# Reordered DMA issue on the sync queue, x normalised one group further ahead on GpSimd, and interleaved ScalarE copies in the pipelined group loop

A Trainium2 kernel in raw Bass, reviewed for correctness before it was run.

## The reference

~~~python
import numpy as np
import jax
import jax.numpy as jnp
def _softmax(x, axis=-1):
    return jax.nn.softmax(x, axis=axis)
def _gelu(x):
    return jax.nn.gelu(x, approximate=True)
def _silu(x):
    return jax.nn.silu(x)
def _sigmoid(x):
    return jax.nn.sigmoid(x)
def _layernorm(x, axis=-1, eps=1e-05):
    m = jnp.mean(x, axis=axis, keepdims=True)
    v = jnp.var(x, axis=axis, keepdims=True)
    return (x - m) / jnp.sqrt(v + eps)
def _scatter_add(tgt, idx, src, axis=0):
    return tgt.at[idx].add(src)
def _segment_sum(src, seg, n):
    return jax.ops.segment_sum(src, seg, n)
kernel_name = 'mk_prb_d1_jaxref_r8_35386a'
def setup_inputs(seed: int=0):
    np.random.seed(seed)
    _w = jnp.asarray
    def _L0_attn_setup():
        import jax, jax.numpy as jnp
        import numpy as np
        B, T, V = (4, 512, 128)
        NB = 64
        C = 32
        key = jax.random.key(seed)
        ks = jax.random.split(key, 8)
        return {'x': jax.random.normal(ks[0], (B, T, V), dtype=jnp.float32), 'basis': jax.random.normal(ks[1], (V, 2 * NB), dtype=jnp.float32), 'q_coeffs': jax.random.normal(ks[2], (C, 2 * NB), dtype=jnp.float32) * 0.02, 'k_coeffs': jax.random.normal(ks[3], (C, 2 * NB), dtype=jnp.float32) * 0.02, 'v_coeffs': jax.random.normal(ks[4], (C, 2 * NB), dtype=jnp.float32) * 0.02, 'o_coeffs': jax.random.normal(ks[5], (C, 2 * NB), dtype=jnp.float32) * 0.02, 'decay_logit': jnp.float32(3.0), 'out_scale': jnp.float32(0.1)}
    _L0_attn_in = _L0_attn_setup()
    def _L0_ffn_setup():
        import jax, jax.numpy as jnp
        import numpy as np
        B, S, H, I, E, K = (4, 256, 128, 512, 4, 2)
        def _layer_norm(h, g, b, eps=1e-05):
            mu = h.mean(-1, keepdims=True)
            var = ((h - mu) ** 2).mean(-1, keepdims=True)
            return (h - mu) * jax.lax.rsqrt(var + eps) * g + b
        key = jax.random.key(seed)
        ks = jax.random.split(key, 24)
        rn = lambda k, shape, s=0.02: jax.random.normal(k, shape, dtype=jnp.float32) * s
        z = lambda shape: jnp.zeros(shape, jnp.float32)
        o = lambda shape: jnp.ones(shape, jnp.float32)
        return {'x': rn(ks[0], (B, S, H), 1.0), 'router_w': rn(ks[1], (H, E)), 'router_b': z((E,)), 'load_balancer': o((E,)), 'sw_w1': rn(ks[2], (H, I)), 'sw_w3': rn(ks[3], (H, I)), 'sw_w2': rn(ks[4], (I, H)), 'me_eq_w': rn(ks[5], (H, H)), 'me_eq_b': z((H,)), 'me_wv': rn(ks[6], (H, H)), 'me_bv': z((H,)), 'me_wo': rn(ks[7], (H, H)), 'me_bo': z((H,)), 'me_c1w': rn(ks[8], (H, 2 * H)), 'me_c1b': z((2 * H,)), 'me_c2w': rn(ks[9], (2 * H, H)), 'me_c2b': z((H,)), 'ce_syn_w': rn(ks[10], (H, H)), 'ce_syn_b': z((H,)), 'ce_wv': rn(ks[11], (H, H)), 'ce_bv': z((H,)), 'ce_wo': rn(ks[12], (H, H)), 'ce_bo': z((H,)), 'ce_n1g': o((H,)), 'ce_n1b': z((H,)), 'ce_f1w': rn(ks[13], (H, 2 * H)), 'ce_f1b': z((2 * H,)), 'ce_f2w': rn(ks[14], (2 * H, H)), 'ce_f2b': z((H,)), 'ce_n2g': o((H,)), 'ce_n2b': z((H,)), 'ce_gen_w': rn(ks[15], (H, H)), 'ce_gen_b': z((H,)), 'ml_w1': rn(ks[16], (H, I)), 'ml_b1': z((I,)), 'ml_w2': rn(ks[17], (I, H)), 'ml_b2': z((H,))}
    _L0_ffn_in = _L0_ffn_setup()
    _d = {'L0_attn_x': _L0_attn_in['x'], 'L0_attn_basis': _L0_attn_in['basis'], 'L0_attn_q_coeffs': _L0_attn_in['q_coeffs'], 'L0_attn_k_coeffs': _L0_attn_in['k_coeffs'], 'L0_attn_v_coeffs': _L0_attn_in['v_coeffs'], 'L0_attn_o_coeffs': _L0_attn_in['o_coeffs'], 'L0_attn_decay_logit': _L0_attn_in['decay_logit'], 'L0_attn_out_scale': _L0_attn_in['out_scale'], 'L0_ffn_router_w': _L0_ffn_in['router_w'], 'L0_ffn_router_b': _L0_ffn_in['router_b'], 'L0_ffn_load_balancer': _L0_ffn_in['load_balancer'], 'L0_ffn_sw_w1': _L0_ffn_in['sw_w1'], 'L0_ffn_sw_w3': _L0_ffn_in['sw_w3'], 'L0_ffn_sw_w2': _L0_ffn_in['sw_w2'], 'L0_ffn_me_eq_w': _L0_ffn_in['me_eq_w'], 'L0_ffn_me_eq_b': _L0_ffn_in['me_eq_b'], 'L0_ffn_me_wv': _L0_ffn_in['me_wv'], 'L0_ffn_me_bv': _L0_ffn_in['me_bv'], 'L0_ffn_me_wo': _L0_ffn_in['me_wo'], 'L0_ffn_me_bo': _L0_ffn_in['me_bo'], 'L0_ffn_me_c1w': _L0_ffn_in['me_c1w'], 'L0_ffn_me_c1b': _L0_ffn_in['me_c1b'], 'L0_ffn_me_c2w': _L0_ffn_in['me_c2w'], 'L0_ffn_me_c2b': _L0_ffn_in['me_c2b'], 'L0_ffn_ce_syn_w': _L0_ffn_in['ce_syn_w'], 'L0_ffn_ce_syn_b': _L0_ffn_in['ce_syn_b'], 'L0_ffn_ce_wv': _L0_ffn_in['ce_wv'], 'L0_ffn_ce_bv': _L0_ffn_in['ce_bv'], 'L0_ffn_ce_wo': _L0_ffn_in['ce_wo'], 'L0_ffn_ce_bo': _L0_ffn_in['ce_bo'], 'L0_ffn_ce_n1g': _L0_ffn_in['ce_n1g'], 'L0_ffn_ce_n1b': _L0_ffn_in['ce_n1b'], 'L0_ffn_ce_f1w': _L0_ffn_in['ce_f1w'], 'L0_ffn_ce_f1b': _L0_ffn_in['ce_f1b'], 'L0_ffn_ce_f2w': _L0_ffn_in['ce_f2w'], 'L0_ffn_ce_f2b': _L0_ffn_in['ce_f2b'], 'L0_ffn_ce_n2g': _L0_ffn_in['ce_n2g'], 'L0_ffn_ce_n2b': _L0_ffn_in['ce_n2b'], 'L0_ffn_ce_gen_w': _L0_ffn_in['ce_gen_w'], 'L0_ffn_ce_gen_b': _L0_ffn_in['ce_gen_b'], 'L0_ffn_ml_w1': _L0_ffn_in['ml_w1'], 'L0_ffn_ml_b1': _L0_ffn_in['ml_b1'], 'L0_ffn_ml_w2': _L0_ffn_in['ml_w2'], 'L0_ffn_ml_b2': _L0_ffn_in['ml_b2']}
    _x0 = _d['L0_attn_x']
    _d['L0_attn_x'] = jax.random.normal(jax.random.fold_in(jax.random.key(seed), 1), (16, 512, 128), dtype=_x0.dtype)
    del _x0
    return _d
def reference(L0_attn_x, L0_attn_basis, L0_attn_q_coeffs, L0_attn_k_coeffs, L0_attn_v_coeffs, L0_attn_o_coeffs, L0_attn_decay_logit, L0_attn_out_scale, L0_ffn_router_w, L0_ffn_router_b, L0_ffn_load_balancer, L0_ffn_sw_w1, L0_ffn_sw_w3, L0_ffn_sw_w2, L0_ffn_me_eq_w, L0_ffn_me_eq_b, L0_ffn_me_wv, L0_ffn_me_bv, L0_ffn_me_wo, L0_ffn_me_bo, L0_ffn_me_c1w, L0_ffn_me_c1b, L0_ffn_me_c2w, L0_ffn_me_c2b, L0_ffn_ce_syn_w, L0_ffn_ce_syn_b, L0_ffn_ce_wv, L0_ffn_ce_bv, L0_ffn_ce_wo, L0_ffn_ce_bo, L0_ffn_ce_n1g, L0_ffn_ce_n1b, L0_ffn_ce_f1w, L0_ffn_ce_f1b, L0_ffn_ce_f2w, L0_ffn_ce_f2b, L0_ffn_ce_n2g, L0_ffn_ce_n2b, L0_ffn_ce_gen_w, L0_ffn_ce_gen_b, L0_ffn_ml_w1, L0_ffn_ml_b1, L0_ffn_ml_w2, L0_ffn_ml_b2):
    def _L0_attn_ref(x, basis, q_coeffs, k_coeffs, v_coeffs, o_coeffs, decay_logit, out_scale):
        import jax, jax.numpy as jnp
        import numpy as np
        B, T, V = (4, 512, 128)
        NB = 64
        C = 32
        q_w = basis @ q_coeffs.T
        k_w = basis @ k_coeffs.T
        v_w = basis @ v_coeffs.T
        o_w = basis @ o_coeffs.T
        queries = x @ q_w
        keys = x @ k_w
        values = x @ v_w
        scores = jnp.einsum('btc,bsc->bts', queries, keys)
        decay = jax.nn.sigmoid(decay_logit)
        t = x.shape[1]
        pos = jnp.arange(t)
        diff = pos[None, :] - pos[:, None]
        causal = (diff > 0).astype(x.dtype)
        decay_weights = decay ** jnp.maximum(diff - 1, 0).astype(x.dtype) * causal
        scores = scores * decay_weights[None]
        retrieved = jnp.einsum('bts,bsc->btc', scores, values)
        return retrieved @ o_w.T * out_scale
    def _L0_ffn_ref(x, router_w, router_b, load_balancer, sw_w1, sw_w3, sw_w2, me_eq_w, me_eq_b, me_wv, me_bv, me_wo, me_bo, me_c1w, me_c1b, me_c2w, me_c2b, ce_syn_w, ce_syn_b, ce_wv, ce_bv, ce_wo, ce_bo, ce_n1g, ce_n1b, ce_f1w, ce_f1b, ce_f2w, ce_f2b, ce_n2g, ce_n2b, ce_gen_w, ce_gen_b, ml_w1, ml_b1, ml_w2, ml_b2):
        import jax, jax.numpy as jnp
        import numpy as np
        B, S, H, I, E, K = (4, 256, 128, 512, 4, 2)
        def _layer_norm(h, g, b, eps=1e-05):
            mu = h.mean(-1, keepdims=True)
            var = ((h - mu) ** 2).mean(-1, keepdims=True)
            return (h - mu) * jax.lax.rsqrt(var + eps) * g + b
        logits = jnp.einsum('bsh,he->bse', x, router_w) + router_b + load_balancer
        rw, sel = jax.lax.top_k(logits, K)
        rw = jax.nn.softmax(rw, axis=-1)
        e0 = jax.nn.silu(x @ sw_w1) * (x @ sw_w3) @ sw_w2
        eq = x @ me_eq_w + me_eq_b
        sym = (eq @ me_wv + me_bv) @ me_wo + me_bo
        e1 = jax.nn.gelu(sym @ me_c1w + me_c1b, approximate=False) @ me_c2w + me_c2b
        syn = x @ ce_syn_w + ce_syn_b
        attn = (syn @ ce_wv + ce_bv) @ ce_wo + ce_bo
        h2 = _layer_norm(syn + attn, ce_n1g, ce_n1b)
        ff = jax.nn.relu(h2 @ ce_f1w + ce_f1b) @ ce_f2w + ce_f2b
        h2 = _layer_norm(h2 + ff, ce_n2g, ce_n2b)
        e2 = h2 @ ce_gen_w + ce_gen_b
        e3 = jax.nn.gelu(x @ ml_w1 + ml_b1, approximate=False) @ ml_w2 + ml_b2
        stack = jnp.stack([e0, e1, e2, e3], axis=2)
        gathered = jnp.take_along_axis(stack, sel[..., None], axis=2)
        return (rw[..., None] * gathered).sum(axis=2)
    x = L0_attn_x
    xn = _layernorm(x, axis=-1)
    x = x + _L0_attn_ref(xn, L0_attn_basis, L0_attn_q_coeffs, L0_attn_k_coeffs, L0_attn_v_coeffs, L0_attn_o_coeffs, L0_attn_decay_logit, L0_attn_out_scale) + _L0_ffn_ref(xn, L0_ffn_router_w, L0_ffn_router_b, L0_ffn_load_balancer, L0_ffn_sw_w1, L0_ffn_sw_w3, L0_ffn_sw_w2, L0_ffn_me_eq_w, L0_ffn_me_eq_b, L0_ffn_me_wv, L0_ffn_me_bv, L0_ffn_me_wo, L0_ffn_me_bo, L0_ffn_me_c1w, L0_ffn_me_c1b, L0_ffn_me_c2w, L0_ffn_me_c2b, L0_ffn_ce_syn_w, L0_ffn_ce_syn_b, L0_ffn_ce_wv, L0_ffn_ce_bv, L0_ffn_ce_wo, L0_ffn_ce_bo, L0_ffn_ce_n1g, L0_ffn_ce_n1b, L0_ffn_ce_f1w, L0_ffn_ce_f1b, L0_ffn_ce_f2w, L0_ffn_ce_f2b, L0_ffn_ce_n2g, L0_ffn_ce_n2b, L0_ffn_ce_gen_w, L0_ffn_ce_gen_b, L0_ffn_ml_w1, L0_ffn_ml_b1, L0_ffn_ml_w2, L0_ffn_ml_b2)
    return x
_drawn_inputs = setup_inputs
def setup_inputs(seed=0):
    import zlib
    import numpy as np
    out = dict(_drawn_inputs(seed))
    spreads = {'L0_ffn_router_b': (0.0, 0.8),
     'L0_ffn_load_balancer': (1.0, 0.6),
     'L0_ffn_me_eq_b': (0.0, 0.8),
     'L0_ffn_me_bv': (0.0, 0.8),
     'L0_ffn_me_bo': (0.0, 2.0),
     'L0_ffn_me_c1b': (0.0, 2.0),
     'L0_ffn_me_c2b': (0.0, 2.0),
     'L0_ffn_ce_syn_b': (0.0, 2.0),
     'L0_ffn_ce_bv': (0.0, 2.0),
     'L0_ffn_ce_bo': (0.0, 2.0),
     'L0_ffn_ce_n1g': (1.0, 0.6),
     'L0_ffn_ce_n1b': (0.0, 2.0),
     'L0_ffn_ce_f1b': (0.0, 2.0),
     'L0_ffn_ce_f2b': (0.0, 2.0),
     'L0_ffn_ce_n2g': (1.0, 0.6),
     'L0_ffn_ce_n2b': (0.0, 2.0),
     'L0_ffn_ce_gen_b': (0.0, 2.0),
     'L0_ffn_ml_b1': (0.0, 2.0),
     'L0_ffn_ml_b2': (0.0, 2.0)}
    factors = {'L0_ffn_router_w': 8.0,
     'L0_ffn_sw_w1': 8.0,
     'L0_ffn_sw_w3': 8.0,
     'L0_ffn_sw_w2': 8.0,
     'L0_ffn_me_eq_w': 8.0,
     'L0_ffn_me_wv': 8.0,
     'L0_ffn_me_wo': 8.0,
     'L0_ffn_me_c1w': 8.0,
     'L0_ffn_me_c2w': 8.0,
     'L0_ffn_ce_syn_w': 49.815,
     'L0_ffn_ce_wv': 47.562,
     'L0_ffn_ce_wo': 46.484,
     'L0_ffn_ce_f1w': 45.824,
     'L0_ffn_ce_f2w': 34.381,
     'L0_ffn_ce_gen_w': 26.579,
     'L0_ffn_ml_w1': 8.0,
     'L0_ffn_ml_w2': 8.0}
    for name, (base, spread) in spreads.items():
        noise = np.random.default_rng([zlib.crc32(name.encode()), seed]).standard_normal(out[name].shape)
        drawn = base * np.exp(spread * noise) if base else spread * noise
        out[name] = jnp.asarray(drawn.astype(out[name].dtype))
    for name, factor in factors.items():
        out[name] = (out[name] * factor).astype(out[name].dtype)
    return out
~~~

## The kernel before

This version passed the check below.

Parts that the change does not touch are left out, as marked.

~~~python
from contextlib import ExitStack
import concourse.bass as bass
from concourse import mybir
F32 = mybir.dt.float32
F32R = mybir.dt.float32r
I32 = mybir.dt.int32
ALU = mybir.AluOpType
ACT = mybir.ActivationFunctionType
AX = mybir.AxisListType
P = 128
GROUPS = 16
T = 512
NT = T // P
PAIRS = GROUPS // 2
C = 32
E = 4
I = 512
EPS = 1e-5
DMA_INC = 16
LOADS = [
    [("ce_x0", P + 1), ("ce_wv", P), ("ce_wo", P)],
    [("basisT", P), ("qkT", 4 * C), ("vcT", C), ("ocT", C), ("router", E)],
# ... lines 23 to 27 left out
COL, LOAD_OF, SPAN = {}, {}, []
# ... lines 29 to 36 left out
WCOLS = _at
VECS = ["me_bv", "me_bo", "me_c1b0", "me_c1b1", "ce_bv", "ce_bo", "n1g", "n1b", "f1b0", "f1b1", "f2b",
        "n2g", "n2b", "ml_b10", "ml_b11", "ml_b12", "ml_b13", "ml_b2"]
ROWS = {"gen_b": (0, P), "router_b": (P, E), "balancer": (P + E, E), "decay_logit": (P + 2 * E, 1),
        "out_scale": (P + 2 * E + 1, 1), "me_c2b": (P + 2 * E + 2, P)}
RCOLS = 2 * (P + E + 1)
# ... lines 43 to 47 left out
SCOLS = _at
WEIGHT_SPLITS = [(SPLIT["w1"], "sw_w1", 2 * I), (SPLIT["ml"], "ml_w1", I + 2 * P), (SPLIT["f2"], "f2w", 2 * P + I + 2 * P)]
FIRST_SPLITS = 2
EX_BANK = {0: 0, 1: 0, 2: 1, 3: 1}
LOGW = P + E
TOKW = LOGW + 3 * C
B = 32
BEHIND = NT - 1
SWAPS = P // B
ZEROTH = BEHIND * P - 1
DIAGONALS = ZEROTH + 1 + 2 * P
UNITS = ["tok0", "tok1", "tok2", "tok3", "a0", "b0", "c0", "c1", "c2", "c3", "st",
         "a1", "b1", "sc", "f1_0", "f1_1", "a2", "b2", "a3", "b3", "e3", "f2", "m0", "m1"]
NU = len(UNITS)
BANKS = 4
assert 2 * NU % BANKS == 0
class Group:
    def __init__(self, pair, off):
        self.pair, self.off = pair, off
        self.par = off % 2
    def next(self):
        return Group(self.pair, self.off + 1)
    def prev(self):
        return Group(self.pair, self.off - 1)
    def count(self, per, n):
        return self.pair * (2 * per) + (self.off * per + n)
    def half(self, per, n):
        return self.pair * per + (self.off // 2 * per + n)
    def index(self):
        return self.pair * 2 + self.off
    def bank(self, unit):
        return (NU * self.off + UNITS.index(unit)) % BANKS
    def uses_before(self, unit):
        return self.pair * (2 * NU // BANKS) + (NU * self.off + UNITS.index(unit)) // BANKS
def two_more(g):
    return not (isinstance(g.pair, int) and g.pair == PAIRS - 1)
def wait(eng, sem, value):
    if not isinstance(value, int) or value > 0:
        eng.wait_ge(sem, value)
def build(nc: bass.Bass, x: bass.AP, weights: bass.AP, vecs: bass.AP, rows: bass.AP, out: bass.AP):
    with ExitStack() as ctx:
        def sb(name, shape, dt=F32):
            return ctx.enter_context(nc.sbuf_tensor(name, shape, dt))
        def sem(name):
            return ctx.enter_context(nc.semaphore(name))
        W = sb("W", [P, WCOLS])
        VEC = sb("VEC", [P, len(VECS)])
        ROW = sb("ROW", [P, RCOLS])
        WH = sb("WH", [P, SCOLS], F32R)
        WL = sb("WL", [P, SCOLS], F32R)
        TH = sb("TH", [P, TOKW], F32R)
        TL = sb("TL", [P, TOKW], F32R)
# ... lines 100 to 117 left out
        X = [sb(f"X{k}", [P, NT, P]) for k in range(2)]
        OUT = [sb(f"OUT{k}", [P, NT, P]) for k in range(2)]
# ... lines 120 to 130 left out
        Q = sb("Q", [3 * C, T], F32R)
        K = sb("K", [3 * C, T], F32R)
# ... lines 133 to 140 left out
        e3b = sb("e3b", [P, NT, P])
        ub = sb("ub", [P, NT, P])
        ut = sb("ut", [P, NT, P])
        h2 = sb("h2", [P, T])
# ... lines 145 to 175 left out
        S = [ctx.enter_context(nc.psum_tensor(f"S{b}", [P, T], F32)) for b in range(BANKS)]
        TR = ctx.enter_context(nc.psum_tensor("TR", [P, T], F32))
        EX = [ctx.enter_context(nc.psum_tensor(f"EX{b}", [P, NT, P], F32)) for b in range(2)]
        ATT = ctx.enter_context(nc.psum_tensor("ATT", [P, NT, P], F32))
# ... lines 180 to 182 left out
        turning = [nc.dram_tensor(f"turning{n}", (P, NT, P), F32, kind="Internal").ap() for n in range(4)]
# ... lines 184 to 256 left out
        e1_turned = sem("e1_turned")
        u_kept = sem("u_kept")
        u_swapped = sem("u_swapped")
        u_whole = sem("u_whole")
        u_turned = sem("u_turned")
# ... lines 262 to 267 left out
        def w(name, first=0, width=None):
            at, full = COL[name]
            return W[:, at + first:at + first + (full if width is None else width)]
        def vec(name):
            n = VECS.index(name)
# ... lines 273 to 276 left out
        ALL = [S[0], S[1], S[2], S[3], EX[0], EX[1], ATT]
        flat = [b[:, :] if len(b.shape) == 2 else b[:, :, :].rearrange("p t n -> p (t n)") for b in ALL]
        FIRST = ["ce1", "oT", "qkv", "ce", "ce_b"]
        MM = FIRST + ["me1", "gen", "me2", "gen_b", "me", "me_b"]
        TAKEN = [name for name in MM if name not in ("ce1", "oT")]
        SETUP_EX = {"me1": 1, "gen": 0, "me2": 1, "gen_b": 0, "me": 1, "me_b": 1}
        bank_of = [n % len(ALL) if n < len(FIRST) else ALL.index(EX[SETUP_EX[MM[n]]]) for n in range(len(MM))]
        def prod(name, rows_=P, cols=P):
            if name == "me_b":
# ... lines 286 to 288 left out
        def turns(eng, turn, tail):
            turn(Group(0, 0), True, False)
            turn(Group(0, 1), False, False)
            with eng.Fori(1, PAIRS - 1) as i:
                turn(Group(i, 0), False, False)
                turn(Group(i, 1), False, False)
            turn(Group(PAIRS - 1, 0), False, False)
            turn(Group(PAIRS - 1, 1), False, True)
            tail(Group(PAIRS - 1, 1))
        @block.sync
        def _(sp):
            def load_x(g):
                sp.dma_start(X[g.par][:, :, :], x[g.index()].rearrange("(t p) h -> p t h", p=P)) \
                    .then_inc(x_loaded[g.par], DMA_INC)
            load_x(Group(0, 0))
            for n, (a, b) in enumerate(SPAN):
                sp.dma_start(W[:, a:b], weights[:, a:b]).then_inc(w_loaded[n], DMA_INC)
            load_x(Group(0, 1))
            for name in ("gen_b", "me_c2b"):
                at, width = ROWS[name]
                sp.dma_start(row(name), rows[0:1, at:at + width].broadcast_to([P, width])) \
                    .then_inc(bias_rows_loaded, DMA_INC)
            at, _ = ROWS["me_c2b"]
            sp.dma_start(c2_bias[:, :], bass.AP(rows.tensor, rows.offset + at, [[1, P], [1, 1]])) \
                .then_inc(c2_bias_loaded, DMA_INC)
            sp.wait_ge(decay_step, DECAY_STEPS)
            diagonals = falling[:, :]
            source, start = diagonals.tensor, diagonals.offset + ZEROTH
            sp.dma_start(depth[:, :], bass.AP(source, start, [diagonals.ap[0], [-1, P], [1, 2]])) \
                .then_inc(depth_loaded, DMA_INC)
            sp.dma_start(mask[:, :], bass.AP(source, start + 1, [diagonals.ap[0], [-1, P], [1, P]])) \
                .then_inc(mask_loaded, DMA_INC)
            for n in range(BEHIND):
                to = reach[n * C:(n + 1) * C, :] if n < 2 else reach_far[:, :]
                sp.dma_start(to, bass.AP(source, start - (P - 1) - n * P,
                                          [diagonals.ap[0], [0, C], [1, BEHIND * P]])) \
                    .then_inc(mask_loaded, DMA_INC)
            def swap_back(dst, way, done):
                for j in range(SWAPS):
                    sp.dma_start(dst[j * B:(j + 1) * B, :, :].rearrange("p t (i q) -> p t i q", q=B),
                                 bass.AP(way.tensor, way.offset + j * B, [[T, B], [P, NT], [B * T, P // B], [1, B]])) \
                        .then_inc(done, DMA_INC)
            def keep_x(g):
                sp.wait_ge(x_normed, g.count(NT, NT))
                sp.dma_start(turning[0], xn[:, :, :]).then_inc(x_kept, DMA_INC)
            def keep_e1(g):
                sp.wait_ge(e1_laid, g.count(1, 1))
                sp.dma_start(turning[3], e1T[:, :, :]).then_inc(e1_kept, DMA_INC)
            def swap_e1(g):
                sp.wait_ge(e1_kept, g.count(DMA_INC, DMA_INC))
                swap_back(e1b, turning[3], e1_swapped)
            def swap_x(g):
                sp.wait_ge(x_kept, g.prev().count(DMA_INC, DMA_INC))
                swap_back(xb, turning[0], x_swapped)
            def keep_e3_and_u(g):
                b = g.bank("e3")
                sp.wait_ge(released[b], g.uses_before("e3") + 1)
                sp.dma_start(turning[1], e3T[:, :, :]).then_inc(e3_kept, DMA_INC)
                b = g.bank("f2")
                sp.wait_ge(released[b], g.uses_before("f2") + 1)
                sp.dma_start(turning[2], u[:, :].rearrange("p (t n) -> p t n", t=NT)).then_inc(u_kept, DMA_INC)
            def swap_e3_and_u(g):
                sp.wait_ge(e3_kept, g.count(DMA_INC, DMA_INC))
                swap_back(e3b, turning[1], e3_swapped)
                sp.wait_ge(u_kept, g.count(DMA_INC, DMA_INC))
                swap_back(ub, turning[2], u_swapped)
            def store(g):
                sp.wait_ge(ex_taken[3], g.count(1, 1))
                sp.dma_start(out[g.index()].rearrange("(t p) h -> p t h", p=P), OUT[g.par][:, :, :]) \
                    .then_inc(out_stored[g.par], DMA_INC)
            def turn(g, first, last):
                if not last:
                    keep_x(g.next())
                if not first:
                    keep_e1(g.prev())
                if not last:
                    swap_x(g.next())
                if not first:
                    swap_e1(g.prev())
                if two_more(g):
                    sp.wait_ge(att_added, g.count(1, 1))
                    load_x(Group(g.pair, g.off + 2))
                if not last:
                    keep_e3_and_u(g)
                if not first:
                    store(g.prev())
                if not last:
                    swap_e3_and_u(g)
            def last_store(g):
                half = NT // 2
                for n in range(2):
                    sp.wait_ge(last_mixed, (n + 1) * half)
                    sp.dma_start(out[g.index()].rearrange("(t p) h -> p t h", p=P)[:, n * half:(n + 1) * half, :],
                                 OUT[g.par][:, n * half:(n + 1) * half, :]).then_inc(out_stored[g.par], DMA_INC)
            turns(sp, turn, last_store)
            for k in range(2):
                sp.wait_ge(out_stored[k], DMA_INC * (PAIRS + k))
        @block.gpsimd
        def _(pool):
            steps = [0]
            def const(ins):
                steps[0] += 1
                ins.then_inc(pool_const, 1)
                pool.wait_ge(pool_const, steps[0])
            const(pool.memset(nhalf[:, :], -0.5))
            const(pool.memset(minus1[:, :], -1.0))
            const(pool.memset(eps4[:, :], EPS))
            const(pool.memset(ident[:, :], 0.0))
            const(pool.memset(back[:, :], 0.0))
            const(pool.affine_select(out=ident[:, :], in_=ident[:, :], compare_op=ALU.not_equal, fill=1.0, base=0,
                                     pattern=[[-1, P]], channel_multiplier=1))
            const(pool.tensor_scalar(center[:, :], ident[:, :], 1.0, -1.0 / P, ALU.mult, ALU.add))
            const(pool.memset(earlier[:, :, :], 0.0))
            for e in range(1, E):
                const(pool.memset(earlier[:, e, 0:e], 1.0))
            def root(k):
                pool.tensor_tensor(veps[k][:, :], mv[k][:, :, 1], eps4[:, :], ALU.add)
                pool.tensor_tensor(negmean[k][:, :], mv[k][:, :, 0], minus1[:, :], ALU.mult)
                pool.drain()
                return pool.tensor_tensor(rstd[k][:, :], veps[k][:, :], nhalf[:, :], ALU.pow)
            def norm(k, src, dst, done):
                root(k)
                pool.drain()
                scale(k, src, dst, done)
            def scale(k, src, dst, done):
                for t in range(NT):
                    pool.tensor_scalar(dst[:, t, :], src[:, t, 0:P], negmean[k][:, t:t + 1], rstd[k][:, t:t + 1],
                                       ALU.add, ALU.mult).then_inc(done, 1)
            def norm_x(g):
                pool.wait_ge(x_stats, g.count(1, 1))
                norm("x", X[g.par], xn, x_normed)
            def norm_spread_x(g):
                pool.wait_ge(x_stats, g.count(1, 1))
                pool.tensor_tensor(veps["x"][:, :], spread[:, :], share[:, :], ALU.mult)
                pool.drain()
                pool.tensor_tensor(veps["x"][:, :], veps["x"][:, :], eps4[:, :], ALU.add)
                pool.drain()
                pool.tensor_tensor(rstd["x"][:, :], veps["x"][:, :], nhalf[:, :], ALU.pow)
                pool.drain()
                scale("x", X[g.par], xn, x_normed)
            pool.wait_ge(x_stats, 1)
            root("x").then_inc(first_root, 1)
            def low_weights(splits):
                for n in splits:
                    first_col, name, width = WEIGHT_SPLITS[n]
                    pool.wait_ge(split_high, n + 1)
                    src = w(name, 0, width)
                    cols = slice(first_col, first_col + width)
                    pool.tensor_tensor(WL[:, cols], src, WH[:, cols], ALU.subtract).then_inc(split_low, 1)
            pool.memset(share[:, :], 1.0 / P)
            pool.wait_ge(x_normed, NT)
            low_weights(range(FIRST_SPLITS))
            def turn(g, first, last):
                pool.wait_ge(c_stats, g.count(1, 1))
                norm("c", pl, n1, c_normed)
                if first:
                    low_weights(range(FIRST_SPLITS, len(WEIGHT_SPLITS)))
                    norm_x(g.next())
                elif not last:
                    norm_spread_x(g.next())
                for j in range(4):
                    pool.wait_ge(hid3_high, g.count(4, j + 1))
                    pool.tensor_tensor(hid3l[:, j, :], hid[3][:, j, :], hid3h[:, j, :], ALU.subtract) \
                        .then_inc(hid3_low, 1)
                pool.wait_ge(hid_high, g.count(1, 1))
                for j in range(2):
                    pool.tensor_tensor(hidl[:, j, :], hid[2][:, j, :], hidh[:, j, :], ALU.subtract) \
                        .then_inc(hid_low, 1)
                weigh(g)
                if not first:
                    root_u(g.prev())
                if last:
                    add_biases(g)
                else:
                    add_bias2(g, first)
                    pool.wait_ge(hid1_high, g.count(1, 1))
                    pool.tensor_tensor(hid1l[:, :, :], hid[1][:, :, :], hid1h[:, :, :], ALU.subtract) \
                        .then_inc(hid1_low, 1)
            def weigh(g):
                pool.wait_ge(tlean_ready, g.count(1, 1))
                pool.wait_ge(route_step, g.count(ROUTE_STEPS, ROUTE_STEPS))
                pool.tensor_tensor(tlean[:, :, :], tlean[:, :, :], half[:, :, :], ALU.mult)
                pool.drain()
                pool.tensor_tensor(coef[g.par][:, :, :], tlean[:, :, :], half[:, :, :], ALU.add)
                pool.drain()
            def add_bias2(g, first):
                if first:
                    pool.wait_ge(setup_took, TAKEN.index("gen_b") + 1)
                pool.wait_ge(att_added, g.count(1, 1))
                wide = [P, NT, P]
                pool.tensor_tensor(bias2[:, :, :], gen_bias[:, :].unsqueeze(1).broadcast_to(wide),
                                   coef[g.par][:, :, 2:3].broadcast_to(wide), ALU.mult)
                pool.drain()
                pool.tensor_tensor(OUT[g.par][:, :, :], OUT[g.par][:, :, :], bias2[:, :, :], ALU.add) \
                    .then_inc(biases_added, 1)
            def add_biases(g):
                pool.wait_ge(bias_rows_loaded, 2 * DMA_INC)
                pool.wait_ge(att_added, g.count(1, 1))
                wide = [P, NT, P]
                pool.tensor_tensor(bias1[:, :, :], row("me_c2b").unsqueeze(1).broadcast_to(wide),
                                   coef[g.par][:, :, 1:2].broadcast_to(wide), ALU.mult)
                pool.tensor_tensor(bias2[:, :, :], gen_bias[:, :].unsqueeze(1).broadcast_to(wide),
                                   coef[g.par][:, :, 2:3].broadcast_to(wide), ALU.mult)
                pool.drain()
                pool.tensor_tensor(bias1[:, :, :], bias1[:, :, :], bias2[:, :, :], ALU.add)
                pool.drain()
                ins = pool.tensor_tensor(OUT[g.par][:, :, :], OUT[g.par][:, :, :], bias1[:, :, :], ALU.add)
                ins.then_inc(biases_added, 1)
            def root_u(g):
                pool.wait_ge(u_stats, g.count(1, 1))
                pool.tensor_tensor(veps["u"][:, :], mv["u"][:, :, 1], eps4[:, :], ALU.add)
                pool.drain()
                pool.tensor_tensor(rstd["u"][:, :], veps["u"][:, :], nhalf[:, :], ALU.pow)
                pool.drain()
                pool.tensor_tensor(coef_r[:, :], coef[g.par][:, :, 2], rstd["u"][:, :], ALU.mult).then_inc(u_scaled, 1)
            turns(pool, turn, root_u)
        @block.scalar
        def _(act):
            small = slice(P, P + 2 * E + 2)
            act.dma_start(ROW[:, small], rows[0:1, small].broadcast_to([P, 2 * E + 2])).then_inc(row_loaded, DMA_INC)
            act.dma_start(VEC[:, :], vecs).then_inc(vec_loaded, DMA_INC)
            act.wait_ge(row_loaded, DMA_INC)
            act.activation(table_pick[:, :], row("decay_logit"), ACT.Gelu)
            act.activation(decay[:, :], row("decay_logit"), ACT.Tanh, scale=0.5).then_inc(decay_tanh, 1)
            def take_x(g):
                act.wait_ge(x_turned, g.count(1, 1))
# ... lines 515 to 532 left out
            qkv = prod("qkv", cols=5 * C)
            act.copy(TH[:, LOGW:LOGW + 2 * C], qkv[:, C:3 * C])
            act.copy(TH[:, LOGW + 2 * C:TOKW], qkv[:, 4 * C:5 * C]).then_inc(fold_high, 1)
            act.copy(TH[:, 0:P], prod("ce")).then_inc(fold_high, 1)
            high_weights(0)
            act.wait_ge(pool_const, POOL_CONSTS)
            act.wait_ge(setup_act, 1)
            for t in range(NT):
                act.copy(back[t * C:(t + 1) * C, t * P:(t + 1) * P], oT[:, :]).then_inc(back_laid, 1)
            take_x(Group(0, 0))
            act.wait_ge(back_laid, NT)
            act.copy(backh[:, :], back[:, :]).then_inc(back_high, 1)
            high_weights(1)
            act.wait_ge(w_loaded[LOAD_OF["gen_w"]], DMA_INC)
            act.mul(gen_s[:, :], w("gen_w"), vec("n2g")).then_inc(setup_act, 1)
            act.copy(bcast[:, 1, :], vec("n2b").broadcast_to([P, P])).then_inc(setup_act, 1)
            def turn(g, first, last):
                def unit(name):
                    act.wait_ge(unit_ready, g.count(NU, UNITS.index(name) + 1))
                    return S[g.bank(name)], released[g.bank(name)]
                def half_gate(j):
                    a, _ = unit(f"a{j}")
                    act.activation(th[:, j, :], a[:, :], ACT.Tanh, scale=0.5).then_inc(th_ready, 1)
                for t in range(NT):
                    tok, _ = unit(f"tok{t}")
                    both = tok[:, LOGW:TOKW].rearrange("p (a c) -> p a c", a=3).unsqueeze(2).broadcast_to([P, 3, 2, C])
                    act.copy(kv[:, t, :, :, :], both).then_inc(kv_taken, 1)
                if first:
                    for n in range(FIRST_SPLITS, len(WEIGHT_SPLITS)):
                        high_weights(n)
                if first:
                    act.wait_ge(depth_loaded, DMA_INC)
                act.wait_ge(kv_taken, g.count(NT, NT))
                act.mul(kd[:, :, :], kv[:, 1:NT, 1, 0, :], depth[:, 0:1]).then_inc(kd_ready, 1)
                half_gate(0)
                act.wait_ge(qk_ready, g.count(1, 1))
                act.copy(Q[0:2 * C, :], qk_bank[0:2 * C, :]).then_inc(qk_high, 1)
                act.copy(K[0:2 * C, :], qk_bank[2 * C:4 * C, :]).then_inc(qk_high, 1)
                for j in range(4):
                    c, free = unit(f"c{j}")
                    act.activation(hid[3][:, j, :], c[:, :], ACT.Gelu, bias=vec(f"ml_b1{j}")).then_inc(free, 1)
                act.copy(Q[2 * C:3 * C, :], qk_bank[0:C, :]).then_inc(q_again, 1)
                st, free = unit("st")
                act.copy(state[:, :], st[0:BEHIND * C, 0:C]).then_inc(free, 1)
                act.wait_ge(c_turned, g.count(1, 1))
                act.activation(h2[:, :], TR[:, :], ACT.Identity, bias=vec("n1b"), scale=vec("n1g")) \
                    .then_inc(h2_ready, 1)
                act.wait_ge(h2_ready, g.count(1, 1))
                act.copy(h2h[:, :], h2[:, :]).then_inc(h2_high, 1)
                half_gate(1)
                for j in range(4):
                    act.wait_ge(released[g.bank(f"c{j}")], g.uses_before(f"c{j}") + 1)
                    act.copy(hid3h[:, j, :], hid[3][:, j, :]).then_inc(hid3_high, 1)
                if not first:
                    lay_e1(g.prev())
                act.wait_ge(found_ready, g.count(1, 1))
                act.copy(foundh[:, :], ATT[:, 0, :]).then_inc(found_taken, 1)
                if first:
                    act.wait_ge(w_loaded[LOAD_OF["sw_w2"]], DMA_INC)
                    act.mul(scaled[:, :], w("sw_w2"), 0.5).then_inc(half_done, 1)
                for j in range(2):
                    f, free = unit(f"f1_{j}")
                    act.activation(hid[2][:, j, :], f[:, :], ACT.Relu, bias=vec(f"f1b{j}")).then_inc(free, 1)
                act.wait_ge(released[g.bank("f1_1")], g.uses_before("f1_1") + 1)
                act.copy(hidh[:, :, :], hid[2][:, :, :]).then_inc(hid_high, 1)
                half_gate(2)
                half_gate(3)
                act.wait_ge(lean_ready, g.count(1, 1))
                act.activation(tlean[:, :, :], lean[:, :, :], ACT.Tanh).then_inc(tlean_ready, 1)
                if two_more(g):
                    x_moments(Group(g.pair, g.off + 2))
                if not last:
                    take_x(g.next())
                wait(act, e3_kept, g.count(DMA_INC, 0))
                e3, free = unit("e3")
                act.activation(e3T[:, :, :].rearrange("p t n -> p (t n)"), e3[:, :], ACT.Identity, bias=vec("ml_b2")).then_inc(free, 1)
                for j in range(2):
                    m, free = unit(f"m{j}")
                    act.activation(hid[1][:, j, :], m[:, :], ACT.Gelu, bias=me_b[:, j:j + 1]).then_inc(free, 1)
                if not last:
                    act.wait_ge(released[g.bank("m1")], g.uses_before("m1") + 1)
                    act.copy(hid1h[:, :, :], hid[1][:, :, :]).then_inc(hid1_high, 1)
            def lay_e1(g):
                act.wait_ge(c2_bias_loaded, DMA_INC)
                wait(act, e1_kept, g.count(DMA_INC, 0))
                act.wait_ge(ex_ready[1], g.count(1, 1))
                act.activation(e1T[:, :, :], EX[EX_BANK[1]][:, :, :], ACT.Identity, bias=c2_bias[:, :]).then_inc(e1_laid, 1)
            def x_moments(g):
                act.wait_ge(x_normed, g.prev().count(NT, NT))
                act.wait_ge(x_loaded[g.par], g.half(DMA_INC, DMA_INC))
                for t in range(NT):
                    act.activation(xsq[:, t, :], X[g.par][:, t, :], ACT.Identity, scale=-1.0 / P,
                                   accum_out=negmean["x"][:, t:t + 1]).then_inc(x_mean, 1)
                act.wait_ge(x_mean, Group(g.pair, g.off - 2).count(NT, NT))
                for t in range(NT):
                    ins = act.activation(xsq[:, t, :], X[g.par][:, t, :], ACT.Square, bias=negmean["x"][:, t:t + 1],
                                         accum_out=spread[:, t:t + 1])
                ins.then_inc(x_stats, 1)
            turns(act, turn, lambda g: None)
        @block.vector
        def _(dve):
            chain = [0]
            def link(ins):
                chain[0] += 1
                ins.then_inc(setup_dve, 1)
                dve.wait_ge(setup_dve, chain[0])
            def x_moments(g):
                dve.wait_ge(x_loaded[g.par], g.half(DMA_INC, DMA_INC))
                for t in range(NT):
                    dve.bn_stats(stats["x"][:, t, :], X[g.par][:, t, :])
                dve.drain()
                for t in range(NT):
                    ins = dve.bn_aggr(mv["x"][:, t, :], stats["x"][:, t, :])
                ins.then_inc(x_stats, 1)
            step = [0]
            def decay_link(ins):
# ... lines 649 to 656 left out
            while n < ZEROTH:
                if step[0] == DECAY_BEFORE_X:
                    x_moments(Group(0, 0))
                more_powers = min(n, ZEROTH - n)
                decay_link(dve.tensor_scalar(falling[:, ZEROTH - n - more_powers:ZEROTH - n],
# ... lines 662 to 691 left out
            def x_low(g):
                dve.wait_ge(x_high, g.count(1, 1))
                dve.tensor_tensor(xl[g.par][:, :], TR[:, :], xh[g.par][:, :], ALU.subtract).then_inc(x_split, 1)
            x_low(Group(0, 0))
            dve.wait_ge(back_high, 1)
            dve.tensor_tensor(backl[:, :], back[:, :], backh[:, :], ALU.subtract).then_inc(back_low, 1)
# ... lines 698 to 724 left out
            def mix(g, e, added, bank=None, ready=None):
                if ready is None:
                    dve.wait_ge(ex_ready[e], g.count(1, 1))
                else:
                    dve.wait_ge(ready, 1)
                dve.wait_ge(added, g.count(1, 1))
                for t in range(NT):
                    ins = dve.scalar_tensor_tensor(out=OUT[g.par][:, t, :], in0=EX[EX_BANK[e] if bank is None else bank][:, t, :],
                                                   scalar=coef[g.par][:, t, e:e + 1], in1=OUT[g.par][:, t, :],
                                                   op0=ALU.mult, op1=ALU.add)
# ... lines 735 to 757 left out
            def turn_u(g):
                dve.wait_ge(u_swapped, g.count(SWAPS * DMA_INC, SWAPS * DMA_INC))
                dve.transpose(ut[:, :, :].rearrange("p t n -> p (t n)"), ub[:, :, :].rearrange("p t n -> p (t n)")) \
                    .then_inc(u_whole, 1)
            def u_moments(g):
# ... lines 763 to 781 left out
            def turn_next(g):
# ... lines 783 to 785 left out
                dve.transpose(TR[:, :], xb[:, :, :].rearrange("p t n -> p (t n)")).then_inc(x_turned, 1)
            def turn(g, first, last):
                def unit(name):
                    dve.wait_ge(unit_ready, g.count(NU, UNITS.index(name) + 1))
# ... lines 790 to 837 left out
                if first:
                    x_moments(g.next())
                if first:
                    fold_first()
                if not first:
                    expert0(g.prev())
                if first:
                    dve.wait_ge(mask_loaded, (1 + BEHIND) * DMA_INC)
# ... lines 846 to 854 left out
                silu(1)
                if not first:
                    turn_u(g.prev())
                found_rest(g)
                if not first:
                    u_moments(g.prev())
                    u_combine(g.prev())
                wait(dve, out_stored[g.par], g.half(DMA_INC, 0))
                dve.wait_ge(att_ready, g.count(1, 1))
# ... lines 864 to 882 left out
                silu(3)
                if not first:
                    sum_expert1(g.prev())
                if not last:
                    turn_next(g)
                if not first and not last:
                    expert2(g.prev())
                f2, free = unit("f2")
                dve.scalar_tensor_tensor(out=u[:, :], in0=f2[:, :], scalar=vec("f2b"), in1=h2[:, :],
                                         op0=ALU.add, op1=ALU.add).then_inc(free, 1)
                if not last:
                    x_low(g.next())
                if last:
                    expert2(g.prev())
                    last_u_moments()
                    u_combine(g)
                if not first:
                    sum_expert3(g.prev())
                if last:
                    mix(g, 3, biases_added, LAST3, last_e3)
                assert rs[0] == ROUTE_STEPS
# ... lines 904 to 931 left out
        def _(pe):
            done = [0]
            def setup(name, n_out, lhsT, rhs=None, rows_=P):
                assert MM[done[0]] == name
                before = [n for n in range(done[0]) if bank_of[n] == bank_of[done[0]]]
                if before:
                    after(MM[before[-1]])
                pairs = ((lhsT, rhs),) if rhs is not None else lhsT
                for n, (a, b) in enumerate(pairs):
                    ins = pe.matmul(prod(name, rows_, n_out), a, b, start=(n == 0), stop=(n == len(pairs) - 1))
# ... lines 942 to 963 left out
            idle_products(IDLE_BEFORE, P // 2)
            turn_x(Group(0, 0))
            idle_products(IDLE_BEHIND, P)
            def fold_first():
# ... lines 968 to 992 left out
            def expert3(g):
                pe.wait_ge(ex_taken[1], g.prev().count(1, 1))
                b = g.bank("e3")
                pe.wait_ge(released[b], g.uses_before("e3") + 1)
# ... lines 997 to 1019 left out
            def last_experts(g):
# ... lines 1021 to 1036 left out
                for t in range(NT):
                    if t == 0:
                        pe.wait_ge(ex_taken[3], g.prev().count(1, 1))
                    elif t == 1:
                        pe.wait_ge(ex_taken[3], g.count(1, 1))
                    elif t == 2:
                        pe.wait_ge(u_read, 1)
                    else:
                        pe.wait_ge(last_step, 1)
                    for j in range(2):
                        ins = pe.matmul(LAST1[t], hid[1][:, j, t * P:(t + 1) * P],
                                        w("me_c2w", j * P, P), start=(j == 0), stop=(j == 1))
                    ins.then_inc(last_tile, 1)
            def turn(g, first, last):
                def fill(name):
                    wait(pe, released[g.bank(name)], g.uses_before(name))
# ... lines 1053 to 1074 left out
                gates(0)
                if not first:
                    pe.wait_ge(att_added, g.prev().count(1, 1))
                for t in range(NT):
                    pe.wait_ge(kv_taken, g.count(NT, t + 1))
# ... lines 1080 to 1103 left out
                ins.then_inc(unit_ready, 1)
                if not first:
                    expert1(g.prev())
                if not first:
                    expert2(g.prev())
                def attend():
                    for name in ("sc", "st"):
# ... lines 1111 to 1120 left out
                if first:
                    fold_second()
                else:
                    attend()
                pe.wait_ge(h2_low, g.count(1, 1))
# ... lines 1126 to 1163 left out
                three("m1", SPLIT["me"] + P, h, l)
                if not last:
                    if first:
                        pe.wait_ge(half_done, 1)
                        pe.wait_ge(setup_took, len(TAKEN))
                    expert0(g)
                if last:
                    b = g.bank("f2")
                    pe.wait_ge(released[b], g.uses_before("f2") + 1)
# ... lines 1173 to 1178 left out
ROUTE_STEPS = 9
DECAY_STEPS = 10
DECAY_BEFORE_X = 8
IDLE_BEFORE = 5
IDLE_BEHIND = 3
POOL_CONSTS = 11
ACT_SETUP = 4
def kernel(**inputs):
    import numpy as np
    import concourse.bacc as bacc
    from concourse.bass_utils import run_bass_kernel_spmd
    a = {k[7:] if k.startswith("L0_ffn_") else k: np.asarray(v) for k, v in inputs.items()}
    def chunks(m):
        return np.concatenate([m[j * P:(j + 1) * P] for j in range(m.shape[0] // P)], axis=1)
# ... lines 1193 to 1223 left out
    args = [nc.dram_tensor(n, v.shape, mybir.dt.from_np(v.dtype), kind="ExternalInput").ap()
            for n, v in arrays.items()]
    out = nc.dram_tensor("out", (GROUPS, T, P), F32, kind="ExternalOutput").ap()
# ... lines 1227 to 1230 left out
~~~

## The change

The change takes work off the critical path of the software-pipelined loop over 16 groups. GpSimd normalises x for group g+2 at the end of turn g, so the sync queue can start the x round trip for the next group as soon as a turn begins. The sync queue's DMAs are regrouped: the store of the previous group and the swap-backs of its u and e3 move to the front of the turn, with u ahead of e3. ScalarE spreads its `hid3h` copies around `lay_e1` and the `foundh` copy, and runs `half_gate(2)` before the `hidh` copy.

~~~diff
--- before.py
+++ after.py
@@ -347,34 +347,32 @@
                 b = g.bank("f2")
                 sp.wait_ge(released[b], g.uses_before("f2") + 1)
                 sp.dma_start(turning[2], u[:, :].rearrange("p (t n) -> p t n", t=NT)).then_inc(u_kept, DMA_INC)
             def swap_e3_and_u(g):
+                sp.wait_ge(u_kept, g.count(DMA_INC, DMA_INC))
+                swap_back(ub, turning[2], u_swapped)
                 sp.wait_ge(e3_kept, g.count(DMA_INC, DMA_INC))
                 swap_back(e3b, turning[1], e3_swapped)
-                sp.wait_ge(u_kept, g.count(DMA_INC, DMA_INC))
-                swap_back(ub, turning[2], u_swapped)
             def store(g):
                 sp.wait_ge(ex_taken[3], g.count(1, 1))
                 sp.dma_start(out[g.index()].rearrange("(t p) h -> p t h", p=P), OUT[g.par][:, :, :]) \
                     .then_inc(out_stored[g.par], DMA_INC)
             def turn(g, first, last):
                 if not last:
                     keep_x(g.next())
                 if not first:
-                    keep_e1(g.prev())
+                    store(g.prev())
                 if not last:
                     swap_x(g.next())
                 if not first:
+                    swap_e3_and_u(g.prev())
+                    keep_e1(g.prev())
                     swap_e1(g.prev())
                 if two_more(g):
                     sp.wait_ge(att_added, g.count(1, 1))
                     load_x(Group(g.pair, g.off + 2))
                 if not last:
                     keep_e3_and_u(g)
-                if not first:
-                    store(g.prev())
-                if not last:
-                    swap_e3_and_u(g)
             def last_store(g):
                 half = NT // 2
                 for n in range(2):
                     sp.wait_ge(last_mixed, (n + 1) * half)
@@ -443,10 +441,8 @@
                 norm("c", pl, n1, c_normed)
                 if first:
                     low_weights(range(FIRST_SPLITS, len(WEIGHT_SPLITS)))
                     norm_x(g.next())
-                elif not last:
-                    norm_spread_x(g.next())
                 for j in range(4):
                     pool.wait_ge(hid3_high, g.count(4, j + 1))
                     pool.tensor_tensor(hid3l[:, j, :], hid[3][:, j, :], hid3h[:, j, :], ALU.subtract) \
                         .then_inc(hid3_low, 1)
@@ -460,8 +456,10 @@
                 if last:
                     add_biases(g)
                 else:
                     add_bias2(g, first)
+                    if two_more(g):
+                        norm_spread_x(Group(g.pair, g.off + 2))
                     pool.wait_ge(hid1_high, g.count(1, 1))
                     pool.tensor_tensor(hid1l[:, :, :], hid[1][:, :, :], hid1h[:, :, :], ALU.subtract) \
                         .then_inc(hid1_low, 1)
             def weigh(g):
@@ -579,24 +577,33 @@
                     .then_inc(h2_ready, 1)
                 act.wait_ge(h2_ready, g.count(1, 1))
                 act.copy(h2h[:, :], h2[:, :]).then_inc(h2_high, 1)
                 half_gate(1)
-                for j in range(4):
+                def high3(j):
                     act.wait_ge(released[g.bank(f"c{j}")], g.uses_before(f"c{j}") + 1)
                     act.copy(hid3h[:, j, :], hid[3][:, j, :]).then_inc(hid3_high, 1)
-                if not first:
+                high3(0)
+                if first:
+                    high3(1)
+                    high3(2)
+                    high3(3)
+                else:
                     lay_e1(g.prev())
+                    high3(1)
                 act.wait_ge(found_ready, g.count(1, 1))
                 act.copy(foundh[:, :], ATT[:, 0, :]).then_inc(found_taken, 1)
+                if not first:
+                    high3(2)
+                    high3(3)
                 if first:
                     act.wait_ge(w_loaded[LOAD_OF["sw_w2"]], DMA_INC)
                     act.mul(scaled[:, :], w("sw_w2"), 0.5).then_inc(half_done, 1)
                 for j in range(2):
                     f, free = unit(f"f1_{j}")
                     act.activation(hid[2][:, j, :], f[:, :], ACT.Relu, bias=vec(f"f1b{j}")).then_inc(free, 1)
+                half_gate(2)
                 act.wait_ge(released[g.bank("f1_1")], g.uses_before("f1_1") + 1)
                 act.copy(hidh[:, :, :], hid[2][:, :, :]).then_inc(hid_high, 1)
-                half_gate(2)
                 half_gate(3)
                 act.wait_ge(lean_ready, g.count(1, 1))
                 act.activation(tlean[:, :, :], lean[:, :, :], ACT.Tanh).then_inc(tlean_ready, 1)
                 if two_more(g):
~~~

## The check

The check is the build for the chip, then a run in the instruction-level simulator with its race detector on. The run must end, and the outputs must be finite and agree with the reference within bounds. The ways it can end:

A. it passes
B. a data race: two accesses to the same memory (SBUF, PSUM or DRAM) that nothing orders, a PSUM bank conflict among them
C. a semaphore race: a wait that different increments can meet, or an increment or clear that is not ordered with a wait and can change what the wait sees
D. deadlock or hang: instructions wait on each other for ever, whether the build finds the cycle, the simulator stops, or the run times out
E. NaN or inf turns up in an output or on the way
F. wrong values: finite, but they differ from the reference by more than the check allows
G. a read of memory that was never written or still holds another tile's data, or an access out of bounds
H. the build refuses the kernel: no space, an operand or instruction that the hardware rules do not allow, or a check of the builder such as low-precision accumulation
I. the chip stops the program with an error

## The review, before the run

**Sync queue order (highest risk).** A `wait_ge` on this queue holds every DMA listed after it. For g = Group(0,1) the new turn runs as follows:

1. `keep_x(Group(0,2))`.
2. `store(Group(0,0))`, which begins with `sp.wait_ge(ex_taken[3], g.count(1, 1))`, so `ex_taken[3] >= 1`.
3. `swap_x(Group(0,2))`.
4. `swap_e3_and_u(Group(0,0))`, then `keep_e1` and `swap_e1` of Group(0,0).

Only VectorE can meet the wait in step 2, and its order did not change. In turn (0,1) it reaches `turn_u(g.prev())`, then `u_moments` and `u_combine`, then `sum_expert1(g.prev())`, `turn_next(g)` and `expert2(g.prev())`. `sum_expert3(g.prev())` comes near the end.

`turn_u(Group(0,0))` opens with `dve.wait_ge(u_swapped, g.count(SWAPS * DMA_INC, SWAPS * DMA_INC))`. With SWAPS = 4 that is `u_swapped >= 64`. The only visible increments of `u_swapped` are the four DMAs of `swap_back(ub, turning[2], u_swapped)` in `swap_e3_and_u`. For group 0 that call is now step 4, behind step 2. Turn (0,0) has only `keep_e3_and_u(g)`, with no swap, so `u_swapped` is still 0.

The cycle is: SP waits for `ex_taken[3] >= 1`, VectorE waits for `u_swapped >= 64`, and SP would issue those swaps only after its wait.

The body of `sum_expert3` is left out, but the argument does not depend on it. The old version passed, so `ex_taken[3]` must follow every write of `OUT` for that group. One of those writes is expert 2's contribution, which needs u back from DRAM.

Two more cycles close through the same store. `swap_x(Group(0,2))` feeds `turn_next` on VectorE, and `swap_e1(Group(0,0))` feeds `sum_expert1`. Both precede `sum_expert3` on VectorE and follow the store on SP. GpSimd stops too.

The old order had no such cycle. The group's swaps were issued at the end of its own turn, and `store(g.prev())` came after everything VectorE needed in the turn.

**Counts.** Group(0,0).count(1,1) = 1 and Group(i,-1).count(1,1) = 2i. The thresholds are right, so the fault is order rather than arithmetic.

**Earlier normalisation of x.** `norm_spread_x(g+2)` overwrites `xn` in turn g.
- The read of `xn` for g+1 by `keep_x` is finished: `swap_x` waits `x_kept`, then SP issues `load_x(g+2)`, and ScalarE needs that load before raising `x_stats`.
- In turn (0,0), `keep_x(Group(0,1))` needs 8, from `norm_x`. In turn (0,1), `keep_x(Group(0,2))` needs 12, reached at GpSimd's end of turn (0,0). Both are met.
- `negmean["x"]` is guarded by ScalarE's wait on `x_normed`.
- `turning[0]` is free for the second keep: SP has passed `released` for f2, and VectorE frees that bank after `turn_next`, which uses the swapped x.

**ScalarE reorder.** `hid3_high` still rises four times per turn, in j order. `half_gate(2)` reads a2 in bank 0; f1_0 and f1_1 are in banks 2 and 3. The previous user of bank 0 is b1, so a2 does not depend on `hidh`. No race or new cycle found here before turn (0,1) stops.

**Shapes, dtypes and numerics.** No operand, layout or arithmetic changed, so there is no new precision loss.

**Least trust:** `store(g.prev())` ahead of `swap_x(g.next())` and `swap_e3_and_u(g.prev())`. The Trainium skill's "Debugging Trainium Hangs" lists an unsatisfiable set of semaphore waits among the usual causes of a hang, and this is one.

Chances: A 2%, B 2%, C 1%, D 93%, E 0.5%, F 0.5%, G 0.5%, H 0.3%, I 0.2%.

Forecast: D

## The result

The version deadlocked.

~~~text
DeadlockException: Deadlock detected!
simulate(): machine quiescent with 47 timeline(s) still parked — deadlock:
  core 0 I-1498: parked on SemWait { wait: SyncWait { sync_type: semaphore, id: 191, ant_name: Some("u_swapped"), wait_mode: sem_ge_imm, wait_value: Some(64), wait_reg: None }, receive_overhead_ns: 7 }
  core 0 I-1500: parked on DeviceAcquire { device: Engine { engine: DVE, component: WAIT_STAGE }, role: OTHER, parts: DeviceParts { mask: 65535, mode: 0 } }
  core 0 I-1502: parked on DeviceAcquire { device: Engine { engine: DVE, component: WAIT_STAGE }, role: OTHER, parts: DeviceParts { mask: 65535, mode: 0 } }
  core 0 I-1503: parked on DeviceAcquire { device: Engine { engine: DVE, component: WAIT_STAGE }, role: OTHER, parts: DeviceParts { mask: 65535, mode: 0 } }
  core 0 I-1504: parked on DeviceAcquire { device: Engine { engine: DVE, component: WAIT_STAGE }, role: OTHER, parts: DeviceParts { mask: 65535, mode: 0 } }
  core 0 I-1505: parked on DeviceAcquire { device: Engine { engine: DVE, component: WAIT_STAGE }, role: OTHER, parts: DeviceParts { mask: 65535, mode: 0 } }
  core 0 I-1506: parked on DeviceAcquire { device: Engine { engine: DVE, component: WAIT_STAGE }, role: OTHER, parts: DeviceParts { mask: 65535, mode: 0 } }
  core 0 I-2582: parked on DeviceAcquire { device: Engine { engine: PE, component: WAIT_STAGE }, role: OTHER, parts: DeviceParts { mask: 65535, mode: 0 } }
  core 0 I-2582: parked on SemWait { wait: SyncWait { sync_type: semaphore, id: 151, ant_name: Some("found_low"), wait_mode: sem_ge_imm, wait_value: Some(2), wait_reg: None }, receive_overhead_ns: 29 }
  core 0 I-2583: parked on DeviceAcquire { device: Engine { engine: PE, component: WAIT_STAGE }, role: OTHER, parts: DeviceParts { mask: 65535, mode: 0 } }
  core 0 I-2584: parked on DeviceAcquire { device: Engine { engine: PE, component: WAIT_STAGE }, role: OTHER, parts: DeviceParts { mask: 65535, mode: 0 } }
  core 0 I-2586: parked on DeviceAcquire { device: Engine { engine: PE, component: WAIT_STAGE }, role: OTHER, parts: DeviceParts { mask: 65535, mode: 0 } }
  core 0 I-2587: parked on DeviceAcquire { device: Engine { engine: PE, component: WAIT_STAGE }, role: OTHER, parts: DeviceParts { mask: 65535, mode: 0 } }
  core 0 I-2588: parked on DeviceAcquire { device: Engine { engine: PE, component: WAIT_STAGE }, role: OTHER, parts: DeviceParts { mask: 65535, mode: 0 } }
  core 0 I-2590: parked on DeviceAcquire { device: Engine { engine: PE, component: WAIT_STAGE }, role: OTHER, parts: DeviceParts { mask: 65535, mode: 0 } }
[cut]
~~~

## The repair

A later version passed the same check. Against the failing version:

~~~diff
--- before.py
+++ after.py
@@ -351,33 +351,35 @@
                 sp.wait_ge(u_kept, g.count(DMA_INC, DMA_INC))
                 swap_back(ub, turning[2], u_swapped)
                 sp.wait_ge(e3_kept, g.count(DMA_INC, DMA_INC))
                 swap_back(e3b, turning[1], e3_swapped)
             def store(g):
                 sp.wait_ge(ex_taken[3], g.count(1, 1))
                 sp.dma_start(out[g.index()].rearrange("(t p) h -> p t h", p=P), OUT[g.par][:, :, :]) \
                     .then_inc(out_stored[g.par], DMA_INC)
             def turn(g, first, last):
-                if not last:
+                if first:
                     keep_x(g.next())
-                if not first:
-                    store(g.prev())
                 if not last:
                     swap_x(g.next())
                 if not first:
                     swap_e3_and_u(g.prev())
                     keep_e1(g.prev())
                     swap_e1(g.prev())
                 if two_more(g):
                     sp.wait_ge(att_added, g.count(1, 1))
                     load_x(Group(g.pair, g.off + 2))
                 if not last:
                     keep_e3_and_u(g)
+                if two_more(g):
+                    keep_x(Group(g.pair, g.off + 2))
+                if not first:
+                    store(g.prev())
             def last_store(g):
                 half = NT // 2
                 for n in range(2):
                     sp.wait_ge(last_mixed, (n + 1) * half)
                     sp.dma_start(out[g.index()].rearrange("(t p) h -> p t h", p=P)[:, n * half:(n + 1) * half, :],
                                  OUT[g.par][:, n * half:(n + 1) * half, :]).then_inc(out_stored[g.par], DMA_INC)
             turns(sp, turn, last_store)
             for k in range(2):
                 sp.wait_ge(out_stored[k], DMA_INC * (PAIRS + k))
~~~

## Which parts matter

Each of these was run through the same check:

- only the part of the repair at lines 360 to 363 (from `if not last:`) of the failing version: deadlocked, as before
- only the part of the repair at lines 375 to 375 (from `def last_store(g):`) of the failing version: failed with a data race ("RaceCondition: Single-core race (core 0) / WRITE(turning0) without proper synchronization with prior op WRITE(turning0) that updates x_kept to 32, but this WRITE only waited on x_kept >= 16. Both are SDMA packets (numbered per (queue, engine) ring, over the whole run, in the order their producers registered them): prior is packets on HWDGE queue of SP (qSPDynamicHW) engines 0,1,2,3,4,5,6,7,8,9,10,11,12,13,14,15 (#24 on engine 0); current is packets on HWDGE queue of SP (qSPDynamicHW) engines 0,1,2,3,4,5,6,7,8,9,10,11,12,13,14,15 (#25 on engine 0): same r")

## Why

**The fault.** In the sync queue's `turn`, `store(g.prev())` now stands ahead of the swaps that VectorE needs before the store's condition can be met. The same change moved the u and e3 swaps of group g out of turn g. They are now issued in the next turn as `swap_e3_and_u(g.prev())`.

**Code order on the sync queue (SP).**
- Turn (0,0) issues `keep_x(Group(0,1))`, `swap_x(Group(0,1))`, the load of Group(0,2) and `keep_e3_and_u(Group(0,0))`. It issues no swap of u.
- Turn (0,1) starts with `keep_x(Group(0,2))`. Next comes `store(Group(0,0))`, which waits for `ex_taken[3] >= 1`. After it come `swap_x(Group(0,2))` and `swap_e3_and_u(Group(0,0))`.

**Code order on VectorE in turn (0,1).** Of the calls that matter here, `turn_u(g.prev())` comes first. `found_rest(g)`, `u_moments`, `u_combine`, `expert2(g.prev())` and `sum_expert3(g.prev())` follow.

`turn_u(Group(0,0))` waits for `SWAPS * DMA_INC` = 4 × 16 = 64 on `u_swapped`. This is the tool's first parked line: `u_swapped`, `wait_value: Some(64)`. Group(0,1) would wait for 128, so the parked instruction belongs to Group(0,0).

The four DMAs that raise `u_swapped` lie behind SP's store wait. The event that meets that wait lies behind VectorE's `turn_u`. Neither can move. TensorE's park on `found_low` at 2 fits as a consequence, since `found_rest(g)` also follows `turn_u`; the bodies that raise and wait on `found_low` are left out.

**Where SP stands.** The printed text shows no SP line. In turn (0,1), the other wait on an engine's progress ahead of the u swaps is the `x_normed >= 12` wait of `keep_x(Group(0,2))`. The run with only the part at line 375 rules it out. There the same wait stands at the end of turn (0,0), and the prior write that "updates x_kept to 32" got past it. The increment of `ex_taken[3]` is on lines left out, so its place on VectorE is inferred from names and from the cycle itself.

**The repair.** The store moves to the end of SP's `turn`, behind `swap_x`, `swap_e3_and_u`, `keep_e1` and `swap_e1`. Everything VectorE needs from SP in that turn is then issued before SP waits for `ex_taken[3]`. That removes the cycle and does not hide it.

The repair also moves `keep_x` for later groups to the end of the turn, two groups ahead and before the store. By reading, this lets the x copy start without waiting for the store, and is not needed against the deadlock. Moving the store alone is not run.

**The part runs.** Each part is half of a move, so neither passes.
- Lines 360 to 363 alone delete the store and every `keep_x` after the first. `x_kept` then stays at 16, while `swap_x(Group(0,2))` waits for 32. SP stops there, again ahead of `swap_e3_and_u(Group(0,0))`. This explains the deadlock by the code; that run's message is not shown.
- Line 375 alone keeps both copies. Group(0,2) is then kept at the end of turn (0,0) and again at the head of turn (0,1). Both write `turning[0]`, and SP had waited only for `x_kept >= 16` in `swap_x(Group(0,1))`. That is the reported race. It comes before the store in code order, so this run does not test the cycle.

**Not faults by themselves.** The earlier `norm_spread_x` on GpSimd, the ScalarE reordering, u before e3, and issuing the swaps one turn later all remain in the version that passed. The later swaps are part of the cycle over `u_swapped`, but only with the store ahead of them.

## On a chip

The same stop would occur on a chip, because the waits and increments on the two queues form a cycle whatever the timing; the run would end in an execution timeout. This rests on the code's order and on the Trainium skill's "Debugging Trainium Hangs", which names an unsatisfiable set of semaphore waits as a cause of hangs; no chip run is shown.

## The review in hindsight

The forecast was right. The deciding step was to list SP's calls for Group(0,1) in order and set them against VectorE's order. That gave "SP waits for `ex_taken[3] >= 1`, VectorE waits for `u_swapped >= 64`", and the tool printed the second of these waits, `u_swapped` at 64. The review also checked that `x_normed` reaches 12 at GpSimd's end of turn (0,0); the part run at line 375 bears out that this wait is met.

Two statements were firmer than the visible code allows. "Two more cycles close through the same store" treats the waits in `turn_next` and `sum_expert1` as read, although their lines are left out and no run tests those cycles. "Only VectorE can meet the wait in step 2" likewise rests on names and on the argument about `OUT`, since no increment of `ex_taken[3]` is printed. The first cycle does not depend on the two extra ones.

The review did not mention TensorE, which the tool shows parked on `found_low` in the wake of VectorE.

## What to carry to other kernels

When DMAs are reordered on one queue, write out that queue's waits and issues for the first two trips beside the consumer engine's order. Check that nothing issued behind a wait is needed to meet that wait. A store that waits for a group's final result belongs behind every transfer on its queue that feeds this result. When a call is moved, remove the old place and add the new one together: here the removal alone deadlocked, and the addition alone wrote the same DRAM buffer twice without order.
